# A change to a kernel

A Trainium2 kernel in raw Bass. Each change is traced through the code before it is run; then its result is given, and at the end why.

## The inputs

The reference program's inputs, by name, type and shape:

~~~text
x: float32 [4, 512, 256]
ctx_1024: float32 [4, 512, 256]
L0_xattn_ln_q_g: float32 [256]
L0_xattn_ln_q_b: float32 [256]
L0_xattn_ln_k_g: float32 [256]
L0_xattn_ln_k_b: float32 [256]
L0_xattn_ln_v_g: float32 [256]
L0_xattn_ln_v_b: float32 [256]
L0_xattn_w_q: float32 [256, 256]
L0_xattn_w_k: float32 [256, 256]
L0_xattn_w_v: float32 [256, 256]
L0_xattn_w_fc: float32 [256, 256]
L0_xattn_b_fc: float32 [256]
~~~

## The kernel

This version passes the check below.

~~~python
from contextlib import ExitStack
import concourse.bass as bass
from concourse import mybir
F32 = mybir.dt.float32
BF16 = mybir.dt.bfloat16
ALU = mybir.AluOpType
ACT = mybir.ActivationFunctionType
AX = mybir.AxisListType
P = 128
B, S, DM = 4, 512, 256
HEADS, HD = 16, 16
G = 4
UNITS = HEADS // G
T = S // P
FT = DM // P
ROWS = 6 * HD
MROWS = 3
TILES = T * G
QUADS = T * UNITS
TAIL = TILES * UNITS - 20
LEAD = 24
EPS = 1e-5
SCALE = float(HD) ** -0.5
QPARTS = ((0, 0, 3), (3, 1, 2), (5, 2, 1))
EARLY_OUT = {(11, 1): (0, 0), (13, 0): (0, 1), (QUADS, 0): (0, 2)}
DMA = 16
def build(nc, x, ctx_in, wq, wk, wv, wfc, ln_cols, b_fc, eye, out):
    with ExitStack() as stack:
        def sb(name, shape, dt=F32):
            return stack.enter_context(nc.sbuf_tensor(name, shape, dt))
        def sem(name):
            return stack.enter_context(nc.semaphore(name))
        q_rows = nc.dram_tensor("q_rows", (B, 2, 6, HD, HEADS // 2, S), BF16, kind="Internal").ap()
        k_rows = nc.dram_tensor("k_rows", (B, 2, 6, HD, HEADS // 2, S), BF16, kind="Internal").ap()
        unit_out = nc.dram_tensor("unit_out", (B, UNITS, G, 32, S), F32, kind="Internal").ap()
        recip_rows = nc.dram_tensor("recip_rows", (B - 1, HEADS, S), F32, kind="Internal").ap()
        ident = sb("ident", [P, P])
        ident_b = sb("ident_b", [P, P], BF16)
        w_sb = {n: sb("w_" + n, [P, FT, DM]) for n in ("q", "k", "v", "fc")}
        lnc = sb("lnc", [P, 6, FT])
        bias = sb("bias", [P, DM])
        eps = sb("eps", [P, 1])
        warm = sb("warm", [P, 1])
        heat = sb("heat", [P, S], BF16)
        xin = sb("xin", [P, B * T, DM])
        cin = sb("cin", [P, B * T, DM])
        xn = sb("xn", [P, 2, T, DM])
        stats = sb("stats", [P, 2 * T, 6])
        mv = sb("mv", [P, 2 * T, 2])
        std = sb("std", [P, 2 * T])
        newton = sb("newton", [P, 4, 2 * T])
        rstd = sb("rstd", [P, 2 * T])
        lnT = sb("lnT", [P, 3, FT, S])
        parts = sb("parts", [P, 4, 3, S], BF16)
        rest = sb("rest", [P, 2, S])
        v_all = sb("v_all", [P, B * T, DM])
        qs = sb("qs", [P, UNITS, G, S], BF16)
        ks = sb("ks", [P, UNITS, G, S], BF16)
        neg_max = sb("neg_max", [P, 4, G, T])
        m_rest = sb("m_rest", [P, 2, G * T])
        m_parts = sb("m_parts", [P, 2, MROWS, G * T], BF16)
        m_rows = sb("m_rows", [MROWS * G * T, 2, P], BF16)
        v_st = sb("v_st", [P, UNITS, T, G, 32])
        zeros = sb("zeros", [P, T * G * HD])
        probs = sb("probs", [P, 4, G, S])
        o_sb = sb("o_sb", [P, 2, S])
        heads_out = cin[:, :, :].rearrange("p a b -> p (a b)").rearrange("p (h t) -> p h t", h=2)
        sums = sb("sums", [P, B - 1, S // 8])
        recips = sb("recips", [P, B - 1, S // 8])
        r_all = sb("r_all", [P, 2, B * S])
        ctxT = sb("ctxT", [P, 2, 2, S])
        ps = stack.enter_context(nc.psum_tensor("ps", [P, 8, S], F32))
        trn = [ps[:, k] for k in (0, 1, 2, 3)]
        prj = [ps[:, k] for k in (4, 5, 6, 7)]
        vps, vps_last = [ps[:, k] for k in (4, 5)], [ps[:, k] for k in (0, 6)]
        st_ps = [ps[:, k] for k in range(4)]
        mx_ps = [ps[:, 2 + 2 * k:4 + 2 * k] for k in range(2)]
        pv_ps = ps[:, 6]
        fc_ps = [[ps[:, k, 0:DM] for k in own] for own in ((4, 5, 7, 0), (1, 2, 3, 6))]
        mt_ps = ps[:, 7, 0:P // 2].bitcast(BF16)
        s_x01, s_lx, s_lc, s_cst, s_wq, s_w = (sem("s_x01"), sem("s_lx"), sem("s_lc"), sem("s_cst"), sem("s_wq"),
                                               sem("s_w"))
        s_ib, s_eps = sem("s_ib"), sem("s_eps")
        s_bs, s_mv, s_sd, s_nw, s_xn = sem("s_bs"), sem("s_mv"), sem("s_sd"), sem("s_nw"), sem("s_xn")
        s_tr, s_tev, s_prj, s_vprj, s_vev = sem("s_tr"), sem("s_tev"), sem("s_prj"), sem("s_vprj"), sem("s_vev")
        s_p1, s_rest, s_p2, s_p3, s_xr = sem("s_p1"), sem("s_rest"), sem("s_p2"), sem("s_p3"), sem("s_xr")
        s_pw = [sem(f"s_pw{k}") for k in range(4)]
        s_load = [sem(f"s_load{g}") for g in range(UNITS)]
        s_mrow = [sem(f"s_mrow{g}") for g in range(UNITS)]
        s_ones, s_vones = sem("s_ones"), sem("s_vones")
        s_mx, s_red, s_mstep, s_mp, s_mt, s_mtev = (sem("s_mx"), sem("s_red"), sem("s_mstep"), sem("s_mp"),
                                                    sem("s_mt"), sem("s_mtev"))
        s_st, s_exp, s_vst, s_pv, s_oev = sem("s_st"), sem("s_exp"), sem("s_vst"), sem("s_pv"), sem("s_oev")
        s_ow = [sem(f"s_ow{k}") for k in range(2)]
        s_dh, s_ds, s_rc, s_rw, s_rr = sem("s_dh"), sem("s_ds"), sem("s_rc"), sem("s_rw"), sem("s_rr")
        s_ct, s_fc, s_fin, s_out = sem("s_ct"), sem("s_fc"), sem("s_fin"), sem("s_out")
        x_t = x.rearrange("b (t p) d -> b p t d", p=P)
        c_t = ctx_in.rearrange("b (t p) d -> b p t d", p=P)
        out_t = out.rearrange("b (t p) d -> b p t d", p=P)
        def score_bank(m, last):
            if last and m >= TAIL:
                return st_ps[m % 4], (2 if m < TAIL + 2 else 4)
            return st_ps[m % 2], 2
        s_zero, s_warm, s_heat = sem("s_zero"), sem("s_warm"), sem("s_heat")
        s_own = {e: sem("s_own_" + e) for e in ("sp", "dve", "pe")}
        def wait_alone(eng, name, semaphore, value):
            eng.wait_ge(semaphore, value)
            eng.sem_inc(s_own[name], 1)
        block = stack.enter_context(nc.Block())
        @block.sync
        def _(sp):
            def load_inputs(b):
                sp.dma_start(xin[:, bass.ts(b, T)], x_t[b]).then_inc(s_lx, DMA)
                sp.dma_start(cin[:, bass.ts(b, T)], c_t[b]).then_inc(s_lc, DMA)
            def write_parts(b, own=range(4)):
                for k in own:
                    wait_alone(sp, "sp", s_p3, 4 * b + k + 1)
                    if k < 2:
                        for row, part, n in QPARTS:
                            dst = q_rows[b, k % 2, row:row + n].rearrange("c d h t -> (d h) c t")
                            src = parts[:, k, part, :].unsqueeze(1).to_broadcast([P, n, S])
                            sp.dma_start(dst, src).then_inc(s_pw[k], DMA)
                    else:
                        for row, n in ((0, 3), (3, 2), (5, 1)):
                            dst = k_rows[b, k % 2, row:row + n].rearrange("c d h t -> (d h) c t")
                            sp.dma_start(dst, parts[:, k, 0:n, :]).then_inc(s_pw[k], DMA)
            def load_stacks(b, g):
                wait_alone(sp, "sp", s_pw[g // 2], 3 * DMA * (b + 1))
                wait_alone(sp, "sp", s_pw[2 + g // 2], 3 * DMA * (b + 1))
                for rows, dst in ((q_rows, qs), (k_rows, ks)):
                    sp.dma_start(dst[0:ROWS, g], rows[b, g // 2, :, :, bass.ts(g % 2, G)].rearrange("c d h t -> (c d) h t"))\
                      .then_inc(s_load[g], DMA)
            def write_max_rows(w, slot, par):
                wait_alone(sp, "sp", s_mtev, w + 1)
                sp.dma_start(qs[ROWS:ROWS + MROWS, slot], m_rows[:, par, :]).then_inc(s_mrow[slot], DMA)
            def store_unit(b, g):
                u = UNITS * b + g
                wait_alone(sp, "sp", s_oev, u + 1)
                sp.dma_start(unit_out[b, g].rearrange("j r t -> (j r) t"), o_sb[:, g % 2, :])\
                  .then_inc(s_ow[g % 2], DMA)
            def fetch_unit(b, g, last=False):
                u = UNITS * b + g
                wait_alone(sp, "sp", s_ow[g % 2], DMA * (2 * b + g // 2 + 1))
                wait_alone(sp, "sp", s_dh, DMA * u)
                wait_alone(sp, "sp", s_ds, DMA * u)
                rows = 64 * (g % 2)
                if last:
                    sp.dma_start(r_all[rows:rows + 64, g // 2, bass.ts(b, S)],
                                 unit_out[b, g, :, HD:32, :].rearrange("j r t -> r j t")).then_inc(s_ds, DMA)
                else:
                    sp.dma_start(sums[32 * g:32 * g + 32, b, :],
                                 unit_out[b, g, :, HD, :].rearrange("j (c w) -> j c w", c=8)).then_inc(s_ds, DMA)
                sp.dma_start(heads_out[rows:rows + 64, g // 2, bass.ts(b, S)],
                             unit_out[b, g, :, 0:HD, :].rearrange("j r t -> r j t"))\
                  .then_inc(s_dh, DMA)
            def write_recips(b):
                wait_alone(sp, "sp", s_rc, b + 1)
                sp.dma_start(recip_rows[b].rearrange("h (c w) -> (h c) w", c=8), recips[:, b, :])\
                  .then_inc(s_rw, DMA)
            def spread_recips(b):
                wait_alone(sp, "sp", s_rw, DMA * (b + 1))
                wait_alone(sp, "sp", s_rr, UNITS * DMA * b)
                for g in range(UNITS):
                    rows = 64 * (g % 2)
                    src = recip_rows[b, bass.ts(g, G), :].unsqueeze(0).to_broadcast([HD, G, S])
                    sp.dma_start(r_all[rows:rows + 64, g // 2, bass.ts(b, S)], src).then_inc(s_rr, DMA)
            def batch(b, first=False, last=False):
                for g in range(UNITS):
                    if g and not last:
                        wait_alone(sp, "sp", s_st, TILES * (UNITS * b + g))
                        load_stacks(b + 1, g - 1)
                    if g:
                        store_unit(b, g - 1)
                    elif not first:
                        store_unit(b - 1, UNITS - 1)
                    if not (last and g == UNITS - 1):
                        write_max_rows(UNITS * b + g + 1, (g + 1) % UNITS, (g + 1) % 2)
                    if g:
                        fetch_unit(b, g - 1, last)
                    elif not first:
                        fetch_unit(b - 1, UNITS - 1)
                    if g >= 2 and not first:
                        write_recips(b - 1) if g == 2 else spread_recips(b - 1)
                if not last:
                    wait_alone(sp, "sp", s_st, TILES * UNITS * (b + 1))
                    load_stacks(b + 1, UNITS - 1)
            sp.dma_start(xin[:, 0:2], x_t[0][:, 0:2]).then_inc(s_x01, DMA)
            sp.dma_start(xin[:, 2:T], x_t[0][:, 2:T]).then_inc(s_lx, DMA)
            sp.dma_start(ident[:, :], eye).then_inc(s_cst, DMA)
            sp.dma_start(lnc[:, :, :], ln_cols).then_inc(s_cst, DMA)
            sp.dma_start(w_sb["q"][:, :, :], wq.rearrange("(f p) n -> p f n", p=P)).then_inc(s_wq, DMA)
            sp.dma_start(cin[:, 0:T], c_t[0]).then_inc(s_lc, DMA)
            for n, w in (("k", wk), ("v", wv), ("fc", wfc)):
                sp.dma_start(w_sb[n][:, :, :], w.rearrange("(f p) n -> p f n", p=P)).then_inc(s_w, DMA)
            sp.dma_start(bias[:, :], b_fc.partition_broadcast(P)).then_inc(s_w, DMA)
            with sp.Fori(1, B) as i:
                wait_alone(sp, "sp", s_lx, DMA * i)
                wait_alone(sp, "sp", s_lc, DMA * i)
                load_inputs(i)
            write_parts(0)
            load_stacks(0, 0)
            load_stacks(0, 1)
            with sp.Fori(1, B - 1) as i:
                write_parts(i)
            load_stacks(0, 2)
            write_parts(B - 1, (0, 1))
            write_max_rows(0, 0, 0)
            write_parts(B - 1, (2, 3))
            load_stacks(0, 3)
            batch(0, first=True)
            with sp.Fori(1, B - 1) as b:
                batch(b)
            batch(B - 1, last=True)
            store_unit(B - 1, UNITS - 1)
            fetch_unit(B - 1, UNITS - 1, last=True)
            with sp.Fori(0, B - 1) as b:
                for h in range(2):
                    wait_alone(sp, "sp", s_fin, T * b + 2 * h + 2)
                    sp.dma_start(out_t[b][:, bass.ts(h, 2)], xin[:, bass.ds(b * T + 2 * h, 2)])\
                      .then_inc(s_out, DMA)
            for first, n in ((0, 2), (2, 1), (3, 1)):
                wait_alone(sp, "sp", s_fin, T * (B - 1) + first + n)
                sp.dma_start(out_t[B - 1][:, first:first + n], xin[:, bass.ds((B - 1) * T + first, n)])\
                  .then_inc(s_out, DMA)
            wait_alone(sp, "sp", s_out, DMA * (2 * B + 1))
        @block.gpsimd
        def _(pool):
            nc.gpsimd.memset(ks[ROWS:P, :, :, :], 1.0).then_inc(s_ones, 1)
            pool.wait_ge(s_ones, 1)
            nc.gpsimd.memset(v_st[:, :, :, :, HD:32], 1.0).then_inc(s_vones, 1)
            nc.gpsimd.memset(zeros[:, :], 0.0).then_inc(s_zero, 1)
            pool.wait_ge(s_zero, 1)
            pool.wait_ge(s_w, 4 * DMA)
            def third_parts(b, own):
                for k in own:
                    pool.wait_ge(s_p2, 4 * b + k + 1)
                    nc.gpsimd.tensor_tensor(parts[:, k, 2, :], rest[:, k % 2, :], parts[:, k, 1, :],
                                            ALU.subtract).then_inc(s_p3, 1)
            def add_bias(b):
                pool.wait_ge(s_xn, 4 * b + 2)
                nc.gpsimd.tensor_tensor(xin[:, bass.ts(b, T)], xin[:, bass.ts(b, T)],
                                        bias[:, :].unsqueeze(1).to_broadcast([P, T, DM]), ALU.add)\
                  .then_inc(s_xr, 1)
            def minus_max_parts(b, g, first=False):
                w = UNITS * b + g
                pool.wait_ge(s_red, 2 * T * (w + 1))
                if not (first and g < 2):
                    pool.wait_ge(s_mt, w - 1)
                src = neg_max[:, g, :, :].rearrange("p j t -> p (j t)")
                mp, mr = m_parts[:, g % 2], m_rest[:, :, :]
                nc.gpsimd.tensor_tensor(mp[:, 0, :], src, zeros[:, 0:G * T], ALU.add).then_inc(s_mstep, 1)
                pool.wait_ge(s_mstep, 4 * w + 1)
                nc.gpsimd.tensor_tensor(mr[:, 0, :], src, mp[:, 0, :], ALU.subtract).then_inc(s_mstep, 1)
                pool.wait_ge(s_mstep, 4 * w + 2)
                nc.gpsimd.tensor_tensor(mp[:, 1, :], mr[:, 0, :], zeros[:, 0:G * T], ALU.add).then_inc(s_mstep, 1)
                pool.wait_ge(s_mstep, 4 * w + 3)
                nc.gpsimd.tensor_tensor(mp[:, 2, :], mr[:, 0, :], mp[:, 1, :], ALU.subtract).then_inc(s_mstep, 1)
                pool.wait_ge(s_mstep, 4 * w + 4)
                pool.sem_inc(s_mp, 1)
            def stage_values(b, g, first=False):
                w = UNITS * b + g
                if not first:
                    pool.wait_ge(s_pv, T * (w - UNITS + 1))
                nc.gpsimd.tensor_tensor(
                    v_st[:, g, :, :, 0:HD],
                    v_all[:, bass.ts(b, T), G * HD * g:G * HD * (g + 1)].rearrange("p t (j d) -> p t j d", j=G),
                    zeros[:, :].rearrange("p (t j d) -> p t j d", t=T, j=G), ALU.add).then_inc(s_vst, 1)
            def divide(b):
                pool.wait_ge(s_dh, DMA * (UNITS * b + 2))
                if b >= 2:
                    pool.wait_ge(s_fc, T * (b - 1))
                if b < B - 1:
                    pool.wait_ge(s_rr, UNITS * DMA * (b + 1))
                else:
                    pool.wait_ge(s_rc, B)
                nc.gpsimd.tensor_tensor(ctxT[:, b % 2, 0, :], heads_out[:, 0, bass.ts(b, S)],
                                        r_all[:, 0, bass.ts(b, S)], ALU.mult).then_inc(s_ct, 1)
                pool.wait_ge(s_dh, DMA * UNITS * (b + 1))
                for t in range(T):
                    if b == B - 1:
                        pool.wait_ge(s_rc, B + 1 + t)
                    nc.gpsimd.tensor_tensor(ctxT[:, b % 2, 1, bass.ts(t, P)], heads_out[:, 1, bass.ts(b * T + t, P)],
                                            r_all[:, 1, bass.ts(b * T + t, P)], ALU.mult).then_inc(s_ct, 1)
            with pool.Fori(0, B - 1) as i:
                third_parts(i, range(4))
                add_bias(i)
            third_parts(B - 1, (0, 1))
            minus_max_parts(0, 0, first=True)
            third_parts(B - 1, (2, 3))
            pool.wait_ge(s_vev, 2 * (B - 1))
            stage_values(0, 0, first=True)
            add_bias(B - 1)
            for g in range(1, UNITS):
                minus_max_parts(0, g, first=True)
                stage_values(0, g, first=True)
            pool.wait_ge(s_vev, 2 * B)
            with pool.Fori(1, B - 1) as b:
                for g in range(UNITS):
                    minus_max_parts(b, g)
                    stage_values(b, g)
            for g in range(UNITS):
                minus_max_parts(B - 1, g)
                stage_values(B - 1, g)
                if g < 2:
                    divide(g)
            divide(2)
            divide(3)
        @block.scalar
        def _(act):
            def sqrt_var(b, which=(0, 1)):
                for n in which:
                    act.wait_ge(s_mv, 2 * b + n + 1)
                    nc.scalar.activation(std[:, bass.ts(n, T)], mv[:, bass.ts(n, T), 1], ACT.Sqrt,
                                         bias=eps[:, 0:1]).then_inc(s_sd, 1)
            def transposed(b, n):
                for f in range(FT):
                    k = FT * min(n, 1) + f
                    act.wait_ge(s_tr, 4 * b + k + 1)
                    nc.scalar.activation(lnT[:, n, f, :], trn[k], ACT.Identity,
                                         scale=lnc[:, 2 * n, f:f + 1], bias=lnc[:, 2 * n + 1, f:f + 1])\
                      .then_inc(s_tev, 1)
            def first_parts(b, own):
                for k in own:
                    act.wait_ge(s_prj, 4 * b + k + 1)
                    act.wait_ge(s_pw[k], 3 * DMA * b)
                    nc.scalar.activation(parts[:, k, 0, :], prj[k], ACT.Identity).then_inc(s_p1, 1)
            def second_parts(b, own):
                for k in own:
                    act.wait_ge(s_rest, 4 * b + k + 1)
                    nc.scalar.activation(parts[:, k, 1, :], rest[:, k % 2, :], ACT.Identity).then_inc(s_p2, 1)
            def values(b, k, vps):
                act.wait_ge(s_vprj, 2 * b + k + 1)
                nc.scalar.activation(v_all[:, bass.ds(b * T + 2 * k, 2)],
                                     vps[k].rearrange("p (t n) -> p t n", t=2), ACT.Identity)\
                  .then_inc(s_vev, 1)
            act.wait_ge(s_eps, 1)
            nc.scalar.activation(warm[:, :], eps[:, :], ACT.Sqrt).then_inc(s_warm, 1)
            sqrt_var(0, (0,))
            act.wait_ge(s_cst, 2 * DMA)
            transposed(0, 0)
            sqrt_var(0, (1,))
            first_parts(0, (0,))
            transposed(0, 1)
            transposed(0, 2)
            first_parts(0, (1,))
            with act.Fori(0, B - 1) as i:
                second_parts(i, (0, 1))
                sqrt_var(i + 1)
                first_parts(i, (2, 3))
                values(i, 0, vps)
                transposed(i + 1, 0)
                second_parts(i, (2, 3))
                values(i, 1, vps)
                transposed(i + 1, 1)
                transposed(i + 1, 2)
                first_parts(i + 1, (0, 1))
            second_parts(B - 1, (0, 1))
            nc.scalar.activation(warm[:, :], eps[:, :], ACT.Exp).then_inc(s_warm, 1)
            first_parts(B - 1, (2, 3))
            values(B - 1, 0, vps_last)
            def max_rows(b, slot, par):
                act.wait_ge(s_mt, UNITS * b + slot + 1)
                nc.scalar.activation(m_rows[:, par, :], mt_ps[0:MROWS * G * T, :], ACT.Identity)\
                  .then_inc(s_mtev, 1)
            def unit_output(b, g):
                u = UNITS * b + g
                act.wait_ge(s_pv, T * (u + 1))
                act.wait_ge(s_ow[g % 2], DMA * (2 * b + g // 2))
                nc.scalar.activation(o_sb[:, g % 2, :], pv_ps, ACT.Identity).then_inc(s_oev, 1)
            def tiles(b, own, last=False, first=False):
                for m in own:
                    g, s, q = m // TILES, m % TILES, m // G
                    act.wait_ge(s_st, TILES * UNITS * b + m + 1)
                    if s % G == 0:
                        act.wait_ge(s_pv, QUADS * b + max(q - 3, 0 if first or q else -3))
                    nc.scalar.activation(probs[:, q % 4, s % G, :], score_bank(m, last)[0], ACT.Exp, scale=SCALE)\
                      .then_inc(s_exp, 1)
                    if s == 3 and not (m == 3 and first):
                        unit_output(b, g - 1) if g else unit_output(b - 1, UNITS - 1)
                    if s == 11 and not (last and g == UNITS - 1):
                        if g:
                            act.wait_ge(s_mrow[g - 1], DMA * (b + 1))
                        else:
                            act.wait_ge(s_mrow[UNITS - 1], DMA * b)
                        max_rows(b, g + 1, (g + 1) % 2)
            max_rows(0, 0, 0)
            second_parts(B - 1, (2, 3))
            values(B - 1, 1, vps_last)
            tiles(0, range(G), first=True)
            with act.Fori(0, B - 1) as b:
                tiles(b, range(G, TILES * UNITS))
                tiles(b + 1, range(G))
            tiles(B - 1, range(G, TILES * UNITS), last=True)
            unit_output(B - 1, UNITS - 1)
        @block.vector
        def _(dve):
            def statistics(b, n):
                head = isinstance(b, int) and b == 0 and n == 0
                dve.wait_ge(s_x01, DMA) if head else dve.wait_ge((s_lx, s_lc)[n], DMA * (b + 1))
                for t in range(T):
                    if head and t == 2:
                        dve.wait_ge(s_lx, DMA)
                    row = (xin, cin)[n][:, bass.ds(b * T + t, 1), :].rearrange("p a d -> p (a d)")
                    last = nc.vector.bn_stats(stats[:, n * T + t, :], row)
                last.then_inc(s_bs, 1)
                wait_alone(dve, "dve", s_bs, 2 * b + n + 1)
                for t in range(T):
                    last = nc.vector.bn_aggr(mv[:, n * T + t, :], stats[:, n * T + t, :])
                last.then_inc(s_mv, 1)
            def inverse_std(own, done):
                y, y2, vy2, corr = (newton[:, k, own] for k in range(4))
                nc.vector.reciprocal(y, std[:, own]).then_inc(s_nw, 1)
                dve.wait_ge(s_nw, done + 1)
                nc.vector.tensor_tensor(y2, y, y, ALU.mult).then_inc(s_nw, 1)
                dve.wait_ge(s_nw, done + 2)
                nc.vector.scalar_tensor_tensor(out=vy2, in0=mv[:, own, 1], scalar=EPS, in1=y2,
                                               op0=ALU.add, op1=ALU.mult).then_inc(s_nw, 1)
                dve.wait_ge(s_nw, done + 3)
                nc.vector.tensor_scalar(corr, vy2, -0.5, 1.5, ALU.mult, ALU.add).then_inc(s_nw, 1)
                dve.wait_ge(s_nw, done + 4)
                nc.vector.tensor_tensor(rstd[:, own], y, corr, ALU.mult).then_inc(s_nw, 1)
                dve.wait_ge(s_nw, done + 5)
            def normalise(b, n):
                if not isinstance(b, int):
                    dve.wait_ge(s_tr, 4 * b - 2 + 2 * n)
                for t in range(T):
                    k = n * T + t
                    row = (xin, cin)[n][:, bass.ds(b * T + t, 1), :].rearrange("p a d -> p (a d)")
                    r = nc.vector.tensor_scalar(xn[:, n, t, :], row, mv[:, k, 0:1], rstd[:, k:k + 1],
                                                ALU.subtract, ALU.mult)
                    if t % 2:
                        r.then_inc(s_xn, 1)
            def rest_of(b, k):
                dve.wait_ge(s_p1, 4 * b + k + 1)
                dve.wait_ge(s_p3, 4 * b + k - 1 if k > 1 else 4 * b)
                nc.vector.tensor_tensor(rest[:, k % 2, :], prj[k], parts[:, k, 0, :], ALU.subtract)\
                  .then_inc(s_rest, 1)
            def max_pair(b, g, k):
                t, h = k // 2, k % 2
                dve.wait_ge(s_mx, 2 * T * (UNITS * b + g) + k + 1)
                nc.vector.tensor_reduce(neg_max[:, g, 2 * h:2 * h + 2, t], mx_ps[h], AX.X, ALU.max,
                                        negate=True).then_inc(s_red, 1)
            nc.vector.memset(eps[:, :], EPS).then_inc(s_eps, 1)
            nc.vector.memset(heat[:, :], 0.0).then_inc(s_heat, 1)
            for n in range(2):
                statistics(0, n)
                dve.wait_ge(s_sd, n + 1)
                inverse_std(bass.ts(n, T), 5 * n)
                normalise(0, n)
            dve.wait_ge(s_cst, 2 * DMA)
            nc.vector.tensor_copy(ident_b[:, :], ident[:, :]).then_inc(s_ib, 1)
            with dve.Fori(0, B - 1) as i:
                for n in range(2):
                    statistics(i + 1, n)
                rest_of(i, 0)
                rest_of(i, 1)
                dve.wait_ge(s_sd, 2 * i + 4)
                inverse_std(slice(0, 2 * T), 5 * i + 10)
                normalise(i + 1, 0)
                rest_of(i, 2)
                rest_of(i, 3)
                normalise(i + 1, 1)
            rest_of(B - 1, 0)
            rest_of(B - 1, 1)
            for k in range(2 * T):
                max_pair(0, 0, k)
            rest_of(B - 1, 2)
            rest_of(B - 1, 3)
            def recip(b):
                dve.wait_ge(s_ds, DMA * UNITS * (b + 1))
                nc.vector.reciprocal(recips[:, b, :], sums[:, b, :]).then_inc(s_rc, 1)
            for g in range(1, UNITS):
                for k in range(2 * T):
                    max_pair(0, g, k)
            with dve.Fori(1, B) as b:
                for g in range(UNITS):
                    dve.wait_ge(s_mp, UNITS * b + g - UNITS + 1)
                    for k in range(2 * T):
                        max_pair(b, g, k)
                    if g == 2:
                        recip(b - 1)
            def recip_rows_of(half, own):
                dve.wait_ge(s_ds, DMA * (UNITS * (B - 1) + 2 * half + 2))
                nc.vector.reciprocal(r_all[:, half, own], r_all[:, half, own]).then_inc(s_rc, 1)
            def add_input(b, tiles=range(T)):
                dve.wait_ge(s_xr, b + 1)
                for t in tiles:
                    dve.wait_ge(s_fc, T * b + t + 1)
                    dst = xin[:, b * T + t, :]
                    nc.vector.tensor_tensor(dst, fc_ps[b % 2][t], dst, ALU.add)\
                      .then_inc(s_fin, 1)
            recip_rows_of(0, bass.ts(B - 1, S))
            for b in range(B - 2):
                add_input(b)
            add_input(B - 2, (0, 1))
            for t in range(T):
                recip_rows_of(1, bass.ts((B - 1) * T + t, P))
            add_input(B - 2, (2, 3))
            add_input(B - 1)
        @block.tensor
        def _(pe):
            def transposes(b, n):
                if not isinstance(b, int):
                    pe.wait_ge(s_tev, 6 * b - (4, 0)[n])
                for t in range(T):
                    if t % 2 == 0:
                        pe.wait_ge(s_xn, 4 * b + 2 * n + t // 2 + 1)
                    for f in range(FT):
                        last = nc.tensor.transpose(trn[FT * n + f][:, bass.ts(t, P)],
                                                   xn[:, n, t, bass.ts(f, P)], ident[:, :])
                        if t == T - 1:
                            last.then_inc(s_tr, 1)
            def projection_step(k, f):
                r = nc.tensor.matmul(prj[k], w_sb["qk"[k // 2]][:, f, bass.ts(k % 2, P)], lnT[:, k // 2, f, :],
                                     start=(f == 0), stop=(f == FT - 1))
                if f == FT - 1:
                    r.then_inc(s_prj, 1)
            def projections(b, n, halves=(0, 1)):
                pe.wait_ge(s_tev, 6 * b + 2 * n + 2)
                for k in (2 * n + half for half in halves):
                    if not isinstance(b, int):
                        if n == 0:
                            pe.wait_ge(s_vev, 2 * b - 1 + k)
                        else:
                            pe.wait_ge(s_rest, 4 * b)
                    for f in range(FT):
                        projection_step(k, f)
            def values_step(k, h, bank):
                for f in range(FT):
                    r = nc.tensor.matmul(bank[:, bass.ts(h, DM)], lnT[:, 2, f, bass.ts(2 * k + h, P)],
                                         w_sb["v"][:, f, :], start=(f == 0), stop=(f == FT - 1))
                if h:
                    r.then_inc(s_vprj, 1)
            def values(b, k):
                pe.wait_ge(s_tev, 6 * b + 6)
                pe.wait_ge(s_rest, 4 * b + k + 1)
                for h in range(2):
                    values_step(k, h, vps[k])
            def max_tile(b, n):
                g, t, j = n // TILES, n % TILES // G, n % G
                b, g = b + g // UNITS, g % UNITS
                if n % TILES == 0:
                    pe.wait_ge(s_load[g], 2 * DMA * (b + 1))
                if j % 2 == 0 and not (isinstance(b, int) and b == 0 and n < 4):
                    pe.wait_ge(s_red, (TILES * UNITS * b + n % (TILES * UNITS)) // 2 - 1 if isinstance(b, int)
                               else TILES * UNITS // 2 * b + n % (TILES * UNITS) // 2 - 1)
                r = nc.tensor.matmul(mx_ps[j // 2][:, j % 2, :], qs[0:ROWS, g, j, bass.ts(t, P)], ks[0:ROWS, g, j, :],
                                     start=True, stop=True)
                if j % 2:
                    r.then_inc(s_mx, 1)
            def max_transpose(b, slot, par):
                w = UNITS * b + slot
                pe.wait_ge(s_mp, w + 1)
                wait_alone(pe, "pe", s_mtev, w)
                nc.tensor.transpose(mt_ps[0:MROWS * G * T, :], m_parts[:, par].rearrange("p c n -> p (c n)"),
                                    ident_b[:, :]).then_inc(s_mt, 1)
            def score_tile(b, m, last=False):
                g, t, j = m // TILES, m % TILES // G, m % G
                if m % TILES == 0:
                    pe.wait_ge(s_mrow[g], DMA * (b + 1))
                bank, back = score_bank(m, last)
                if m > 1:
                    pe.wait_ge(s_exp, TILES * UNITS * b + m + 1 - back)
                elif m == 0:
                    pe.wait_ge(s_exp, TILES * UNITS * b)
                if last and m in (TAIL + 2, TAIL + 3):
                    pe.wait_ge(s_red, TILES * UNITS * B // 2)
                nc.tensor.matmul(bank, ks[0:ROWS + MROWS, g, j, bass.ts(t, P)], qs[0:ROWS + MROWS, g, j, :],
                                 start=True, stop=True).then_inc(s_st, 1)
            def values_product(b, q, half):
                g, t = q // T, q % T
                u = UNITS * b + g
                if half == 0:
                    if t == 0:
                        pe.wait_ge(s_vst, u + 1)
                        pe.wait_ge(s_oev, u)
                    pe.wait_ge(s_exp, TILES * UNITS * b + G * (q + 1))
                own = bass.ts(half, S // 2)
                for j in range(G):
                    last = nc.tensor.matmul(pv_ps[32 * j:32 * j + 32, own], v_st[:, g, t, j, :],
                                            probs[:, q % 4, j, own], start=(t == 0 and half == 0),
                                            stop=(t == T - 1 and half == 1), skip_group_check=True)
                if half:
                    last.then_inc(s_pv, 1)
            def output_tile(b, t):
                if b >= 2:
                    pe.wait_ge(s_fin, T * (b - 2) + t + 1)
                if (b, t) == (1, T - 1):
                    pe.wait_ge(s_oev, B * UNITS)
                pe.wait_ge(s_ct, (T + 1) * b + t + 2)
                for half in range(2):
                    last = nc.tensor.matmul(fc_ps[b % 2][t], ctxT[:, b % 2, half, bass.ts(t, P)],
                                            w_sb["fc"][:, half, :], start=(half == 0), stop=(half == 1))
                last.then_inc(s_fc, 1)
            def quad(b, q, last=False, first=False):
                score, bound = G * q, TILES * UNITS if last else 2 * TILES * UNITS
                for half in range(2):
                    for j in (2 * half, 2 * half + 1):
                        score_tile(b, score + j, last)
                        if score + j + LEAD < bound:
                            max_tile(b, score + j + LEAD)
                    if half and q % T == T - 2 and not (last and q > QUADS - T):
                        max_transpose(b, q // T + 1, (q // T + 1) % 2)
                    if last and (q, half) in EARLY_OUT:
                        pe.wait_ge(s_red, TILES * UNITS * B // 2)
                        output_tile(*EARLY_OUT[q, half])
                    if q:
                        values_product(b, q - 1, half)
                    elif not first:
                        values_product(b - 1, QUADS - 1, half)
            pe.wait_ge(s_heat, 1)
            for k in range(16):
                nc.tensor.matmul(ps[:, 7], heat[:, 0:P], heat[:, :], start=True, stop=True)
            pe.wait_ge(s_cst, 2 * DMA)
            transposes(0, 0)
            for k in range(4):
                nc.tensor.matmul(ps[:, 7], heat[:, 0:P], heat[:, :], start=True, stop=True)
            pe.wait_ge(s_wq, DMA)
            projections(0, 0, (0,))
            transposes(0, 1)
            projections(0, 0, (1,))
            pe.wait_ge(s_w, 4 * DMA)
            with pe.Fori(0, B - 1) as i:
                projections(i, 1)
                values(i, 0)
                transposes(i + 1, 0)
                values(i, 1)
                transposes(i + 1, 1)
                projections(i + 1, 0)
            done = B - 1
            steps = [("k", k, f) for k in (2, 3) for f in range(FT)] + [("v", k, h) for k in range(2) for h in range(2)]
            pe.wait_ge(s_ones, 1)
            pe.wait_ge(s_tev, 6 * done + 6)
            for n in range(LEAD):
                if n == 2:
                    pe.wait_ge(s_rest, 4 * done + 2)
                if n == TILES + 4:
                    pe.wait_ge(s_ib, 1)
                    pe.wait_ge(s_rest, 4 * B)
                    max_transpose(0, 0, 0)
                max_tile(0, n)
                if n % 2 and (n < TILES - 4 or n in (TILES + 1, TILES + 5)):
                    kind, k, part = steps.pop(0)
                    if kind == "k":
                        projection_step(k, part)
                    else:
                        if (k, part) == (1, 0):
                            pe.wait_ge(s_rest, 4 * done + 3)
                        values_step(k, part, vps_last[k])
            pe.wait_ge(s_vev, 2 * B - 1)
            quad(0, 0, first=True)
            pe.wait_ge(s_vev, 2 * B)
            pe.wait_ge(s_vones, 1)
            with pe.Fori(0, B - 1) as b:
                for q in range(1, QUADS):
                    quad(b, q)
                quad(b + 1, 0)
            for q in range(1, QUADS):
                quad(B - 1, q, last=True)
            pe.wait_ge(s_mtev, B * UNITS)
            output_tile(*EARLY_OUT[QUADS, 0])
            for half in range(2):
                values_product(B - 1, QUADS - 1, half)
            for b in range(B):
                for t in range(T):
                    if (b, t) not in EARLY_OUT.values():
                        output_tile(b, t)
def kernel(x, ctx_1024, L0_xattn_ln_q_g, L0_xattn_ln_q_b, L0_xattn_ln_k_g, L0_xattn_ln_k_b, L0_xattn_ln_v_g,
           L0_xattn_ln_v_b, L0_xattn_w_q, L0_xattn_w_k, L0_xattn_w_v, L0_xattn_w_fc, L0_xattn_b_fc):
    import numpy as np
    import concourse.bacc as bacc
    from concourse.bass_utils import run_bass_kernel_spmd
    def by_dimension(w):
        return np.ascontiguousarray(np.asarray(w).T.reshape(DM, 2, HEADS // 2, HD).transpose(0, 1, 3, 2)
                                    .reshape(DM, DM))
    vectors = (L0_xattn_ln_q_g, L0_xattn_ln_q_b, L0_xattn_ln_k_g, L0_xattn_ln_k_b, L0_xattn_ln_v_g, L0_xattn_ln_v_b)
    arrays = {
        "x": np.asarray(x),
        "context": np.asarray(ctx_1024),
        "wqT": by_dimension(L0_xattn_w_q),
        "wkT": by_dimension(L0_xattn_w_k),
        "wvT": np.ascontiguousarray(np.asarray(L0_xattn_w_v).T),
        "wfcT": np.ascontiguousarray(np.asarray(L0_xattn_w_fc).T.reshape(2, UNITS // 2, G, HD, DM)
                                     .transpose(0, 1, 3, 2, 4).reshape(DM, DM)),
        "ln_cols": np.ascontiguousarray(np.stack([np.asarray(v).reshape(FT, P) for v in vectors]).transpose(2, 0, 1)),
        "b_fc": np.asarray(L0_xattn_b_fc),
        "eye": np.eye(P, dtype=np.float32),
    }
    nc = bacc.Bacc("TRN2", target_bir_lowering=False, num_devices=1)
    args = [nc.dram_tensor(n, a.shape, mybir.dt.from_np(a.dtype), kind="ExternalInput").ap()
            for n, a in arrays.items()]
    out = nc.dram_tensor("out", (B, S, DM), F32, kind="ExternalOutput").ap()
    build(nc, *args, out)
    result = run_bass_kernel_spmd(nc, [arrays], core_ids=[0])
    return result.results[0]["out"]
~~~

## The check

Each version is built for the chip and then run in the instruction-level simulator with its race detector on. The run must end, and the outputs must be finite and agree with the reference within bounds. A version can fail by a data race, a semaphore race, a deadlock, NaN or inf, wrong values, a read of memory that it has not written, or a refusal by the build. The simulator fills memory that was never written with NaN and refuses most reads of bytes that still belong to an earlier tile. The race detector takes semaphore waits and drains, with what follows from them, as order. Queue order serves between TensorE's matmuls and transposes, except in the row-tile case below; on another engine it does not order a compute instruction's write after an earlier compute instruction's read, whatever the distance. It also counts as data races, when nothing orders them, two engines on one PSUM bank and 32-partition quadrant, reads included; two matmuls from different row tiles of one tiling mode into one bank and quadrant; and two Pool instructions in which different Q7 cores both read or both write the same 16 partitions, the cores being counted from each operand's start partition. A wait on an engine's compute instruction covers its earlier compute instructions. Most reads of SBUF or PSUM bytes last written under another tensor's name are refused, padding included.

## Change 1, to the kernel above

~~~diff
--- before.py
+++ after.py
@@ -23,6 +23,7 @@
 SCALE = float(HD) ** -0.5
 QPARTS = ((0, 0, 3), (3, 1, 2), (5, 2, 1))
 EARLY_OUT = {(11, 1): (0, 0), (13, 0): (0, 1), (QUADS, 0): (0, 2)}
+EARLY_PAIRS = 2
 DMA = 16
 def build(nc, x, ctx_in, wq, wk, wv, wfc, ln_cols, b_fc, eye, out):
     with ExitStack() as stack:
@@ -75,6 +76,7 @@
         vps, vps_last = [ps[:, k] for k in (4, 5)], [ps[:, k] for k in (0, 6)]
         st_ps = [ps[:, k] for k in range(4)]
         mx_ps = [ps[:, 2 + 2 * k:4 + 2 * k] for k in range(2)]
+        early_mx = ps[:, 6:8]
         pv_ps = ps[:, 6]
         fc_ps = [[ps[:, k, 0:DM] for k in own] for own in ((4, 5, 7, 0), (1, 2, 3, 6))]
         mt_ps = ps[:, 7, 0:P // 2].bitcast(BF16)
@@ -97,6 +99,10 @@
         x_t = x.rearrange("b (t p) d -> b p t d", p=P)
         c_t = ctx_in.rearrange("b (t p) d -> b p t d", p=P)
         out_t = out.rearrange("b (t p) d -> b p t d", p=P)
+        def is_zero(b):
+            return isinstance(b, int) and b == 0
+        def max_bank(b, k):
+            return early_mx if is_zero(b) and k < EARLY_PAIRS else mx_ps[k % 2]
         def score_bank(m, last):
             if last and m >= TAIL:
                 return st_ps[m % 4], (2 if m < TAIL + 2 else 4)
@@ -395,7 +401,7 @@
         @block.vector
         def _(dve):
             def statistics(b, n):
-                head = isinstance(b, int) and b == 0 and n == 0
+                head = is_zero(b) and n == 0
                 dve.wait_ge(s_x01, DMA) if head else dve.wait_ge((s_lx, s_lc)[n], DMA * (b + 1))
                 for t in range(T):
                     if head and t == 2:
@@ -421,7 +427,7 @@
                 nc.vector.tensor_tensor(rstd[:, own], y, corr, ALU.mult).then_inc(s_nw, 1)
                 dve.wait_ge(s_nw, done + 5)
             def normalise(b, n):
-                if not isinstance(b, int):
+                if not is_zero(b):
                     dve.wait_ge(s_tr, 4 * b - 2 + 2 * n)
                 for t in range(T):
                     k = n * T + t
@@ -435,10 +441,10 @@
                 dve.wait_ge(s_p3, 4 * b + k - 1 if k > 1 else 4 * b)
                 nc.vector.tensor_tensor(rest[:, k % 2, :], prj[k], parts[:, k, 0, :], ALU.subtract)\
                   .then_inc(s_rest, 1)
-            def max_pair(b, g, k):
+            def max_pair(b, g, k, bank=None):
                 t, h = k // 2, k % 2
                 dve.wait_ge(s_mx, 2 * T * (UNITS * b + g) + k + 1)
-                nc.vector.tensor_reduce(neg_max[:, g, 2 * h:2 * h + 2, t], mx_ps[h], AX.X, ALU.max,
+                nc.vector.tensor_reduce(neg_max[:, g, 2 * h:2 * h + 2, t], mx_ps[h] if bank is None else bank, AX.X, ALU.max,
                                         negate=True).then_inc(s_red, 1)
             nc.vector.memset(eps[:, :], EPS).then_inc(s_eps, 1)
             nc.vector.memset(heat[:, :], 0.0).then_inc(s_heat, 1)
@@ -449,7 +455,7 @@
                 normalise(0, n)
             dve.wait_ge(s_cst, 2 * DMA)
             nc.vector.tensor_copy(ident_b[:, :], ident[:, :]).then_inc(s_ib, 1)
-            with dve.Fori(0, B - 1) as i:
+            def phase1(i, early_pairs=0):
                 for n in range(2):
                     statistics(i + 1, n)
                 rest_of(i, 0)
@@ -460,9 +466,14 @@
                 rest_of(i, 2)
                 rest_of(i, 3)
                 normalise(i + 1, 1)
+                for k in range(early_pairs):
+                    max_pair(0, 0, k, early_mx)
+            with dve.Fori(0, B - 2) as i:
+                phase1(i)
+            phase1(B - 2, EARLY_PAIRS)
             rest_of(B - 1, 0)
             rest_of(B - 1, 1)
-            for k in range(2 * T):
+            for k in range(EARLY_PAIRS, 2 * T):
                 max_pair(0, 0, k)
             rest_of(B - 1, 2)
             rest_of(B - 1, 3)
@@ -500,7 +511,7 @@
         @block.tensor
         def _(pe):
             def transposes(b, n):
-                if not isinstance(b, int):
+                if not is_zero(b):
                     pe.wait_ge(s_tev, 6 * b - (4, 0)[n])
                 for t in range(T):
                     if t % 2 == 0:
@@ -518,7 +529,7 @@
             def projections(b, n, halves=(0, 1)):
                 pe.wait_ge(s_tev, 6 * b + 2 * n + 2)
                 for k in (2 * n + half for half in halves):
-                    if not isinstance(b, int):
+                    if not is_zero(b):
                         if n == 0:
                             pe.wait_ge(s_vev, 2 * b - 1 + k)
                         else:
@@ -541,10 +552,14 @@
                 b, g = b + g // UNITS, g % UNITS
                 if n % TILES == 0:
                     pe.wait_ge(s_load[g], 2 * DMA * (b + 1))
-                if j % 2 == 0 and not (isinstance(b, int) and b == 0 and n < 4):
+                if is_zero(b) and 0 < n < 2 * EARLY_PAIRS:
+                    if j % 2 == 0:
+                        pe.wait_ge(s_red, n // 2)
+                elif j % 2 == 0 and n:
                     pe.wait_ge(s_red, (TILES * UNITS * b + n % (TILES * UNITS)) // 2 - 1 if isinstance(b, int)
                                else TILES * UNITS // 2 * b + n % (TILES * UNITS) // 2 - 1)
-                r = nc.tensor.matmul(mx_ps[j // 2][:, j % 2, :], qs[0:ROWS, g, j, bass.ts(t, P)], ks[0:ROWS, g, j, :],
+                bank = early_mx if is_zero(b) and n < 2 * EARLY_PAIRS else mx_ps[j // 2]
+                r = nc.tensor.matmul(bank[:, j % 2, :], qs[0:ROWS, g, j, bass.ts(t, P)], ks[0:ROWS, g, j, :],
                                      start=True, stop=True)
                 if j % 2:
                     r.then_inc(s_mx, 1)
@@ -620,26 +635,37 @@
             transposes(0, 1)
             projections(0, 0, (1,))
             pe.wait_ge(s_w, 4 * DMA)
-            with pe.Fori(0, B - 1) as i:
+            def phase1(i, early=False):
                 projections(i, 1)
                 values(i, 0)
                 transposes(i + 1, 0)
+                if early:
+                    pe.wait_ge(s_rest, 4 * i + 4)
+                    max_tile(0, 0)
+                    max_tile(0, 1)
                 values(i, 1)
                 transposes(i + 1, 1)
+                if early:
+                    max_tile(0, 2)
+                    max_tile(0, 3)
                 projections(i + 1, 0)
+            with pe.Fori(0, B - 2) as i:
+                phase1(i)
+            phase1(B - 2, early=True)
             done = B - 1
             steps = [("k", k, f) for k in (2, 3) for f in range(FT)] + [("v", k, h) for k in range(2) for h in range(2)]
             pe.wait_ge(s_ones, 1)
             pe.wait_ge(s_tev, 6 * done + 6)
-            for n in range(LEAD):
-                if n == 2:
+            for n in range(2 * EARLY_PAIRS, LEAD):
+                if n == 2 * EARLY_PAIRS + 2:
+                    pe.wait_ge(s_red, EARLY_PAIRS)
                     pe.wait_ge(s_rest, 4 * done + 2)
                 if n == TILES + 4:
                     pe.wait_ge(s_ib, 1)
                     pe.wait_ge(s_rest, 4 * B)
                     max_transpose(0, 0, 0)
                 max_tile(0, n)
-                if n % 2 and (n < TILES - 4 or n in (TILES + 1, TILES + 5)):
+                if n % 2 and (n < TILES or n in (TILES + 1, TILES + 5)):
                     kind, k, part = steps.pop(0)
                     if kind == "k":
                         projection_step(k, part)
~~~

### Trace

1. The hunks, in order.
 - `EARLY_PAIRS = 2`: a constant.
 - `early_mx = ps[:, 6:8]`: a view of PSUM banks 6 and 7, which are also `prj[2]` and `prj[3]`.
 - `is_zero`, `max_bank`: helpers; `max_bank` is not called in the printed code.
 - `statistics`, `normalise`: the test becomes `is_zero(b)`, so a nonzero integer batch keeps its waits.
 - `max_pair`: takes an optional bank.
 - DVE loop: `Fori(0, B - 2)` plus an unrolled `phase1(2, 2)` ending in two early `max_pair` calls; the later loop starts at k=2.
 - PE `transposes`, `projections`: same test change.
 - `max_tile`: new wait rule, and `early_mx` for n<4 at batch 0.
 - PE loop: unrolled `phase1(2, early=True)` with tiles 0 to 3 inside; the later loop runs n=4 to 23, with waits moved to n=6 and the step condition widened to `n < TILES`.

2. Unrolled integer batches: do they keep their waits? On PE, `transposes(3, 0)` waits `s_tev` 18-4=14 and `transposes(3, 1)` waits 18. `projections(2, 1)` waits `s_rest` 8. `projections(3, 0)` waits `s_tev` 20 and `s_vev` 5, then 6. On DVE, `normalise(3, 0)` waits `s_tr` 10 and `normalise(3, 1)` waits 12. These equal what the register form gave at those trips, because `if not is_zero(b):` is true for 2 and 3. In `inverse_std`, `5 * i + 10` is 20 at i=2: the initial 10 plus two trips of 5, as needed.

3. First early write of banks 6 and 7. The batch-2 projections for k=2,3 live there, read by ACT `first_parts(2, (2, 3))` and DVE `rest_of(2, 2)` and `rest_of(2, 3)`. PE executes `pe.wait_ge(s_rest, 4 * i + 4)`, value 12, before `max_tile(0, 0)`. That is the count after `rest_of(2, 3)`, and each `rest_of` itself waited for `s_p1`, so ACT's reads are covered too. Tile 0 goes to bank 6 and tile 1 to bank 7; both are free.

4. Operands of the early tiles. `max_tile(0, 0)` waits `s_load[0]` at 32. SP issues `load_stacks(0, 0)` right after `write_parts(0)`, so it does not depend on batch 2's projections. The matmul reads rows `0:ROWS` of `qs` and `ks`, all written by those DMAs; the later `s_ones` memset covers rows 96 up only. Every byte read has a writer under that name.

5. Can the wait on `s_rest` 12 lock up? DVE reaches `rest_of(2, 3)` after `normalise(3, 0)`, needing `s_p1` 12 and `s_p3` 10. ACT's `first_parts(2, (2, 3))` needs `s_prj` 12, which PE posted in `projections(2, 1)` before this point. Pool's `third_parts(2, ...)` needs `s_p2` 9 and 10, which ACT posts in `second_parts(2, (0, 1))` beforehand. None needs PE work after the wait. DVE's early `max_pair` calls need `s_mx` 1 and 2; PE posts those after `transposes(3, 0)` and `transposes(3, 1)`, whose `s_xn` inputs DVE has already produced. No cycle.

6. Tiles 2 and 3 over tiles 0 and 1. At n=2, `pe.wait_ge(s_red, n // 2)` waits for 1, the increment of `max_pair(0, 0, 0, early_mx)`. So the reduction of pair 0 is complete before bank 6 is overwritten. Pair 1 then sits in banks 6 and 7, posts `s_mx`=2, and DVE's k=1 reduction will post `s_red`=2.

7. The later loop, first trips.
 - n=4: the early test fails (4 is not below 4), and j=0 gives `s_red` >= 4//2-1 = 1. The tile goes to `mx_ps[0]`, banks 2,3. Those were `trn[2]` and `trn[3]`, whose evacuation `s_tev` 24 covers.
 - n=5: j=1, no wait; bank 3; `s_mx`=3. Then `n % 2 and (n < TILES ...)` is true and `steps.pop(0)` gives `("k", 2, 0)`, so `projection_step(2, 0)` issues a matmul to `prj[2]`, bank 6.
 - n=6: only now `pe.wait_ge(s_red, EARLY_PAIRS)` (2) and `s_rest` 14.

8. Is the bank 6 write at n=5 ordered after DVE's second early reduction, which reads `early_mx`, banks 6 and 7? That reduction completes with `s_red`=2. PE has waited only for `s_red` 1, which pair 0 satisfies. `projection_step` contains no wait.

9. Could another PE wait between tile 3 and that matmul imply it? `projections(3, 0)` waits `s_tev` 20 and `s_vev` 5 and 6, all ACT work on batch 2 values and the n=0 transposes. `s_tev` 24 comes from ACT `transposed(3, 2)`, which depends on PE's `s_tr` and, through it, on DVE's `normalise(3, 1)`; that stands before the `max_pair` calls on DVE. ACT waits on no later DVE increment before `transposed(3, 2)` finishes. `s_ones` is an early Pool memset. No path carries `s_red`=2 to PE. The write and the read are unordered, on the same bank and all four quadrants. The Trainium skill's PSUM page says two engines on one bank and quadrant collide, with no arbitration by the hardware.

10. Does elapsed time help? Four projection matmuls and tiles 4 and 5 separate the accesses on PE, so the reduction probably finishes first and values may be right. No semaphore states it, and the race detector takes waits and drains as order.

11. Step count: odd n of 5,7,9,11,13,15,17,21 gives 8 pops for 4 "k" and 4 "v" entries, so the list is exhausted exactly. The step at n=7, `("k", 2, 1)`, falls after the n=6 wait.

12. Remaining places. n=6 uses `mx_ps[1]`, banks 4,5, after `s_rest` 14 covers `rest_of(3, 0)` and `rest_of(3, 1)`. n=8 waits `s_red` 3 for banks 2,3, matching pair 2. For register batches `j % 2 == 0 and n` is never blocked by n=0, since `quad` starts at n=24. DVE's k=2 to 7 read `mx_ps[k % 2]`, agreeing with PE.

13. Weighing: the one fault found is that `projection_step(2, 0)` at n=5 overwrites bank 6 while only the first early reduction is guaranteed finished; the wait for the second is one trip too late. It stands on every schedule as a missing order. The forecast is a data race between the TensorE write of bank 6 and the VectorE reduction.

Verdict before the run: it fails with a data race (chance of passing: 4 in 100).

### Result

The version failed with a data race.

~~~text
PsumBankConflict: PSUM bank conflict (core 0): PE WRITE(ps) and the earlier DVE READ(ps) both use PSUM bank 6, partitions 0-31, and nothing orders them: the earlier instruction is DVE instruction #138 and engine PE is only synchronized with DVE instructions through #137.
Prior Instruction I-2001 : DVE TensorReduce wait:S[s_mx]>=2 out=[dt.float32@neg_max_set+8:[[64, 128], [4, 2]]] in=[dt.float32@ps_set+3072:[[4096, 128], [512, 2], [1, 512]]] op=AluOpType.max axis=AxisListType.X negate=True  update:S[s_red]++1
Current Instruction I-2497 :  PE Matmult out=[dt.float32@ps_set+3072:[[4096, 128], [1, 512]]] in=[dt.float32@lnT_set+1024:[[3072, 128], [1, 512]], dt.float32@w_k_set:[[512, 128], [1, 128]]] start_tensor_calc=True stop_tensor_calc=False tile_size=(128, 128) tile_position=(0, 0) 
~~~

## Trying a fix

Steps 7 to 9 found it. DVE #138, waiting `s_mx` >= 2, is the second early reduction over banks 6 and 7; PE's sync through #137 is `s_red` 1. The bank 6 matmul is `projection_step(2, 0)` at n=5. The wait for 2 must precede it.

~~~diff
--- before.py
+++ after.py
@@ -657,7 +657,7 @@
             pe.wait_ge(s_ones, 1)
             pe.wait_ge(s_tev, 6 * done + 6)
+            pe.wait_ge(s_red, EARLY_PAIRS)
             for n in range(2 * EARLY_PAIRS, LEAD):
                 if n == 2 * EARLY_PAIRS + 2:
-                    pe.wait_ge(s_red, EARLY_PAIRS)
                     pe.wait_ge(s_rest, 4 * done + 2)
                 if n == TILES + 4:
~~~

With `s_red` 2 held before n=4, both early reductions end before any new write of banks 6 and 7, and ACT's later reads follow through `s_prj`. The wait cannot lock: `s_mx` 2 comes from tile 3, issued earlier, and `normalise(3, 1)` needs only `s_tr` 12. The shifted value steps keep `s_rest` 15 reachable, since `s_mx` 8 is posted at n=15 and `s_prj` 15 at n=7. A hidden second fault remains the main risk. Chance of passing: 91 in 100.

The patched version passed the check.

The run confirms the cause and, for the check, that the earlier wait does not lock and hides no second fault; the patched version was not run on a chip. The patch cures the fault. It orders a little more than needed: tiles 4 and 5 use banks 2 and 3, yet now wait for the second early reduction, so their overlap with it is given up. By the code, a wait between tile 5 and the `projection_step` of that trip would also do; that was not run. The early tiles stay.

## Why change 1 failed

The deciding rule is in the check and in the Trainium skill's PSUM page: two engines on one bank and quadrant must be ordered. Before the change no reduction read bank 6; its DVE reader `rest_of(2, 2)` was covered, because ACT waits `s_rest` 12 in `second_parts` before posting `s_tev` 24. A chip would raise `PSUM_COLLISION` if the accesses overlapped; PE's intervening work makes that less likely.

The trace in hindsight. The forecast was right; steps 8 and 9 decided it and hold. Step 4 calls the `s_ones` memset later, but it is Pool's first instruction; what comes later is PE's wait for it. The recounts of steps 7, 11 and 12 hold. The patched version's pass settles, for the check, the questions of steps 2 to 5 and 12 about the unrolled waits, operands, lock-up and later tiles. Step 10's estimate that the reduction "probably finishes first" was not tested.

To carry over. When a reduction is moved onto PSUM banks that a later matmul also writes, check that the matmul's first write to those banks is ordered after the last of these reductions, by a wait on its count or by a chain of waits that implies it, counting interleaved work such as `steps.pop(0)` trip by trip.
